# A change to a kernel

A Trainium2 kernel in raw Bass. Each change is traced through the code before it is run; then its result is given, and at the end why.

## The inputs

The reference program's inputs, by name, type and shape:

~~~text
x: float32 [2, 512, 128]
ctx_1024: float32 [2, 77, 128]
g_xattn: float32 [4]
g_ffn: float32 [4]
L0_xattn_Wq: float32 [128, 128]
L0_xattn_Wk: float32 [128, 128]
L0_xattn_Wv: float32 [128, 128]
L0_xattn_Wp: float32 [128, 128]
L0_xattn_focusing_factor: float32 []
L0_ffn_norm_weight: float32 [128]
L0_ffn_router_weight: float32 [16, 128]
L0_ffn_router_bias: float32 [16]
L0_ffn_fc1_weight: float32 [16, 512, 128]
L0_ffn_fc1_bias: float32 [16, 512]
L0_ffn_fc2_weight: float32 [16, 128, 512]
L0_ffn_fc2_bias: float32 [16, 128]
L1_xattn_Wq: float32 [128, 128]
L1_xattn_Wk: float32 [128, 128]
L1_xattn_Wv: float32 [128, 128]
L1_xattn_Wo: float32 [128, 128]
L1_xattn_pre_g: float32 [128]
L1_xattn_pre_b: float32 [128]
L1_xattn_ln_g: float32 [128]
L1_xattn_ln_b: float32 [128]
L1_ffn_Wq: float32 [128, 128]
L1_ffn_bq: float32 [128]
L1_ffn_Wk: float32 [128, 128]
L1_ffn_bk: float32 [128]
L1_ffn_Wv: float32 [128, 128]
L1_ffn_bv: float32 [128]
L1_ffn_Wo: float32 [128, 128]
L1_ffn_bo: float32 [128]
L1_ffn_Wg: float32 [128, 8]
L1_ffn_bg: float32 [8]
L1_ffn_W1: float32 [8, 128, 512]
L1_ffn_b1: float32 [8, 512]
L1_ffn_W2: float32 [8, 512, 128]
L1_ffn_b2: float32 [8, 128]
L1_ffn_g1: float32 [128]
L1_ffn_be1: float32 [128]
L1_ffn_g2: float32 [128]
L1_ffn_be2: float32 [128]
L2_xattn_W_q: float32 [128, 128]
L2_xattn_W_k: float32 [128, 128]
L2_xattn_W_v: float32 [128, 128]
L2_xattn_W_o: float32 [128, 128]
L2_xattn_b_o: float32 [128]
L2_ffn_router_w: float32 [128, 9]
L2_ffn_router_b: float32 [9]
L2_ffn_w1: float32 [8, 128, 512]
L2_ffn_w2: float32 [8, 512, 128]
L3_xattn_ln_gamma: float32 [128]
L3_xattn_ln_beta: float32 [128]
L3_xattn_w_q: float32 [128, 1024]
L3_xattn_w_kv: float32 [128, 2048]
L3_xattn_w_out: float32 [1024, 128]
L3_xattn_b_out: float32 [128]
L3_xattn_gate: float32 [1]
L3_ffn_w_router: float32 [128, 8]
L3_ffn_w1: float32 [8, 128, 512]
L3_ffn_b1: float32 [8, 512]
L3_ffn_w2: float32 [8, 512, 128]
L3_ffn_b2: float32 [8, 128]
~~~

## The kernel

This version passes the check below. Parts that the changes do not touch are left out, as marked.

~~~python
from contextlib import ExitStack
import numpy as np
import concourse.bass as bass
from concourse import mybir
F32 = mybir.dt.float32
BF16 = mybir.dt.bfloat16
U32 = mybir.dt.uint32
ALU = mybir.AluOpType
ACT = mybir.ActivationFunctionType
AX = mybir.AxisListType
P = 128
D = 128
B = 2
N = 512
T = B * N
NT = T // P
HT = NT // B
C = 77
F = 512
FC = F // P
SLOTS = 64
E0 = 16
E = 8
# ... lines 24 to 30 stand in the diff
CROSS_KEPT = 12000
UNITS0, QUERIES0, VW0 = {1: 0, 2: NT, 3: 3 * NT}, {1: 0, 2: B, 3: 2 * B}, {1: 0, 2: B, 3: 3 * B}
UPW = 2 * F + FC
BLOCKS = 15
ALL = B * BLOCKS
LATER = BLOCKS - E
LAST = 5
ROWS = BLOCKS * P + N
NEG = -3.0e38
W_PARTS = [("ctxT", B * C), ("L0_WqT", D), ("L0_WkT", D), ("L0_WvT", D), ("L0_WpT", D), ("L0_routerT", 32), ("router_b", 1),
           ("L1x_Wq", D), ("L1x_Wk", D), ("L1x_Wv", D), ("L1x_Wo", D),
           ("L1f_Wq", D), ("L1f_WqR", D), ("L1f_Wk", D), ("L1f_WkR", D), ("L1f_Wv", D), ("L1f_Wo", D),
           ("L1f_Wg", E), ("L2x_WqT", D), ("L2x_Wk", D), ("L2x_Wv", D), ("L2x_Wo", D), ("L2f_router", E + 1),
           ("L3x_wqT", 1024), ("L3x_wk", 1024), ("L3x_wv", 1024), ("L3x_wout", 1024), ("L3f_router", E),
           ("pre_g", 1), ("pre_b", 1), ("L3_gamma", 1), ("L3_beta", 1),
           ("norm_col", 1), ("bq", 1), ("bqR", 1), ("bk", 1), ("bkR", 1)]
R_PARTS = [("g_xattn", 4), ("g_ffn", 4), ("gate", 1), ("focus", 1), ("ln_g", D), ("ln_b", D),
           ("bv", D), ("bo", D), ("g1", D), ("be1", D), ("g2", D), ("be2", D), ("bg", E),
           ("L2_bo", D), ("L2_router_b", E + 1), ("b_out", D)]
C_PARTS = [("ident", P), ("mask16", 16), ("mask8", 8), ("mask2", 2), ("blocks", D), ("order8", 8), ("order9", 9),
           ("own16", 16), ("cos", N), ("sin", N), ("iota", SLOTS // 2), ("pairsel", PAIRS * P), ("earlier", P), ("same", P),
           ("tri", P // 2), ("ones16", P // 2), ("base8", E), ("over8", E), ("later", 7), ("spare", HT), ("last_id", LAST), ("count128", P), ("fills", 3)]
def columns(parts):
    at, out = 0, {}
    for name, n in parts:
        out[name] = (at, n)
        at += n
    return out, at
W_AT, W_COLS = columns(W_PARTS)
W_FIRST = W_AT["L1x_Wq"][0]
R_AT, R_COLS = columns(R_PARTS)
R_FIRST = R_AT["ln_g"][0]
C_AT, C_COLS = columns(C_PARTS)
C_FIRST = C_AT["cos"][0]
def shape_constants():
    c = np.zeros((P, C_COLS), np.float32)
    def put(name, a):
        at, n = C_AT[name]
        c[0:a.shape[0], at:at + n] = a
# ... lines 70 to 84 left out
    sel = np.zeros((E0, PAIRS, P))
    for pair in range(PAIRS):
        for m in range(P):
            sel[2 * pair + m // SLOTS, pair, m] = 1
# ... lines 89 to 91 left out
    put("pairsel", sel.reshape(E0, PAIRS * P))
# ... lines 93 to 96 left out
    slots = np.tile(1 + np.arange(SLOTS, dtype=np.float32), (P, 1)).view(np.uint32) >> 16
# ... lines 98 to 107 left out
def build(nc, wpack, rpack, cpack, ones_in, ctx_rows, x_in, up0, up, b_l0, b2_l1, b2_l3, scratch, rows, out):
    with ExitStack() as ctx:
        def sb(name, shape, dt=F32):
            return ctx.enter_context(nc.sbuf_tensor(name, shape, dt))
        sems = {}
        def sem(name):
            if name not in sems:
                sems[name] = ctx.enter_context(nc.semaphore(name))
            return sems[name]
        Wt = sb("Wt", [P, W_COLS])
        Rt = sb("Rt", [P, R_COLS])
        Ct = sb("Ct", [P, C_COLS])
        CX = sb("CX", [C, B, D])
        B0 = sb("B0", [E0, D])
        B2 = sb("B2", [E, 2, D])
        RINGW = sb("RINGW", [P, RING, UPW])
# ... lines 124 to 154 left out
        BIG = sb("BIG", [P, 22528])
        PS = ctx.enter_context(nc.psum_tensor("PS", [P, 8, 512], F32))
        def w(name, a=0, b=None):
            at, n = W_AT[name]
            return Wt[:, at + a:at + (n if b is None else b)]
        def r(name, rows=P):
            at, n = R_AT[name]
            return Rt[0:rows, at:at + n]
        def c(name, rows=P):
            at, n = C_AT[name]
            return Ct[0:rows, at:at + n]
        ident = c("ident")
        big_at = [0]
        def big(rows, cols, dt=F32):
            n = cols if dt == F32 else (cols + 1) // 2
            a = BIG[0:rows, big_at[0]:big_at[0] + n]
            big_at[0] += n
            assert big_at[0] <= 22528, big_at[0]
            return a if dt == F32 else a.bitcast(dt)
        big_at[0] = 0
        KF = big(C, B * D).rearrange("p (b d) -> p b d", b=B)
        FW = B * D + B * N
        FALL = [big(P, FW) for _ in range(2)]
        FPARTS = ((C, 0, B * D), (P, B * D, B * D + N), (P, B * D + N, FW))
        FT = [[a[0:rows, lo:hi] for a in FALL] for rows, lo, hi in FPARTS]
        FR = [big(P, FW, BF16).rearrange("p (a f) -> p a f", f=D) for _ in range(4)]
        VA = big(C, B * (D + 2)).rearrange("p (b d) -> p b d", b=B)
        KVM = big(P, B * (D + 16)).rearrange("p (b d) -> p b d", b=B)
        QF = big(P, T).rearrange("p (t d) -> p t d", t=NT)
        QT = big(P, T)
        big_at[0] = 0
        LG, LW, ONESR = (big(P, T // 4) for _ in range(3))
        OVER, EVEN, OVERC, EVENC = (big(P, T // 4) for _ in range(4))
        TOP = big(P, SLOTS)
        TOPS = big(E0, 4 * SLOTS)
        M8 = big(E0, 8)
        BOUND, TOTALS = big(P, 1), big(P, 2)
        S0 = big(P, NT * T, BF16).rearrange("p (t s) -> p t s", t=NT)
        S0T = big(P, PAIRS * T, BF16).rearrange("p (q t) -> p q t", q=PAIRS)
        XP = big(P, NT * 3 * D, BF16).rearrange("p (t i d) -> p t i d", t=NT, i=3)
        WP = big(P, NT * 48, BF16).rearrange("p (t i e) -> p t i e", t=NT, i=3)
        XET = YT
# ... lines 197 to 202 stand in the diff
            vt = [big(P, B * units * UW).rearrange("p (b u w) -> p b u w", b=B, u=units) for _ in range(2 if k == 3 else 1)]
            raw = [big(P, chunks * B * C).rearrange("p (c b k) -> p c b k", c=chunks, b=B) for _ in range(2)]
            end = big_at[0]
            if k > 1:
                big_at[0] = CROSS_KEPT
            kt = big(P, B * heads * C).rearrange("p (b h k) -> p b h k", b=B, h=heads)
            vw = big(P, B * units * UW).rearrange("p (b u i d) -> p b u i d", b=B, u=units, i=UB)
            if k == 1:
                big_at[0] = 0
            sc = [big(P, UW) for _ in range(4)]
            pt = [big(P, UW) for _ in range(3)]
            x = dict(vt=vt, raw=raw, kt=kt, vw=vw, sc=sc, pt=pt)
            if k > 1:
                assert end <= CROSS_KEPT
# ... lines 217 to 222 stand in the diff
        QS = big(75, 16 * T, BF16).rearrange("p (h t) -> p h t", h=16)
        KS = big(75, 16 * T, BF16).rearrange("p (h t) -> p h t", h=16)
        VS = big(P, NT * 16 * 32).rearrange("p (t h d) -> p t h d", t=NT, h=16)
        flat_acc = ACC[:, :, :].rearrange("p t d -> p (t d)")
        PIE = [RINGW[:, j, 0:512].bitcast(BF16) for j in range(6)]
        PR = [a[:, n * N:(n + 1) * N] for a in (YT[:, :], flat_acc) for n in (0, 1)] + [big(P, N) for _ in range(4)]
        TURNED = [RG[:, :], RK[:, :]]
        flat_y = Y[:, :, :].rearrange("p t d -> p (t d)")
        PARTS = [[RG[:, :], flat_y[:, 0:N], flat_y[:, N:2 * N]], [RK[:, :], YT[:, 0:N], YT[:, N:2 * N]]]
        JUNK = [TMP[:, :], flat_y[:, 0:N], flat_y[:, N:2 * N]]
        def high(a):
            return a.bitcast(BF16).rearrange("p (n i) -> p n i", i=2)[:, :, 1]
        def big_from(at, rows, cols):
            big_at[0] = at
            return big(rows, cols)
        big_at[0] = 1024
        XT = [big(P, FC * P) for _ in range(2)]
        HBLK = [big(P, FC * P).rearrange("p (c s) -> p c s", c=FC) for _ in range(2)]
        YS = [YT[:, n * D:(n + 1) * D] for n in range(4)]
        XS1 = big_from(7000, P, BLOCKS * D).rearrange("p (n d) -> p n d", n=BLOCKS)
        XS2 = big_from(21504, P, LATER * D).rearrange("p (n d) -> p n d", n=LATER)
        PLACED = [ACC[:, 0:HT, :], ACC[:, HT:NT, :], Y[:, 0:HT, :], YT[:, N:2 * N].rearrange("p (e r) -> p e r", e=HT)]
        SGR = big_from(12000, P, 4 * N)
# ... lines 246 to 249 left out
        YG = {kb: big_from(at, P, HT * 2 * D).rearrange("p (t i d) -> p t i d", t=HT, i=2) for kb, at in YG_AT.items()}
        def rows_in(k, lo, hi):
            if k == 1:
                return XS1[:, lo:hi, :]
            return Y[:, lo:hi, :] if hi <= E else XS2[:, lo - E:hi - E, :]
# ... lines 255 to 279 left out
        FS = sb("FS", [P, 3, 12])
        MPB = sb("MPB", [P, HT, 3, 4], BF16)
        def bc(ap, n, axis):
            a = ap.unsqueeze(axis)
            shape = list(a.shape)
            shape[axis] = n
            return a.to_broadcast(shape)
# ... lines 287 to 290 left out
        ROUTE = [Route(b) for b in range(B)]
# ... lines 292 to 294 left out
            return range(4 * (g % 4), min(4 * (g % 4) + 4, BLOCKS))
        def routed(k):
            return E + 1 if k == 2 else E
        def route(k, b):
            return B * (k - 1) + b
        ROUTER = {1: "L1f_Wg", 2: "L2f_router", 3: "L3f_router"}
        GATED = {1: 0, 3: B}
        TURN_AT, LOGITS_AT, RANK_AT = {1: 1, 2: 0, 3: 0}, {1: 3, 2: 1, 3: 1}, {1: 6, 2: 4, 3: 4}
        COMB_AT = {1: (8, 12), 3: (15, 19)}
        PREPARE_AT, SCORED_AT = {1: (9,), 2: (4, 6, 8)}, {1: (14, 16, 18), 2: (10, 12, 14)}
        VW_AT, NEXT_AT = {1: (19, 21, 23, 25), 2: (16, 18, 20, 22)}, {1: 27, 2: 25}
        RETURN_AT, ROWS_AT = {1: (20, 22, 24, 25), 2: (21, 23, 24), 3: (23,)}, {1: 11, 2: 15, 3: 15}
        LATER_TURN = {1: 2, 4: 12, 5: 17}
        SPLIT_AT, SHARES_AT = 9, 14
        OWN_NORMS = 4
        SCORED0 = {2: 0, 3: 3}
        NORM_OF = {(2, 1): 16, (2, 0): 17, (3, 1): 20, (3, 0): 21}
        APPLY_STEP, BIAS_STEP = {2: 6, 3: 6}, 10
        def turn_at(k, g):
            if k > 1 and g in LATER_TURN:
                return LATER_TURN[g]
            first = BLOCKS * (g // 4) + group_of(g).start
            before = BLOCKS * ((g - 1) // 4) + group_of(g - 1).start
            return max(before, first - 4) + (k == 1 and g == 4)
# ... lines 319 to 333 stand in the diff
        QK_BANKS = ((0, 2), (6, 0))
        LAST_MAX = [(5, 3), (5, 4), (5, 5), (5, 6), (5, 7), (6, 0), (6, 1), (6, 2)]
        AHEAD = 4
        def MAX_AHEAD(g, p):
            if g == 0:
                units = range(AHEAD + 2 * p, AHEAD + 2 * p + 2) if p < 4 else range(AHEAD + 4 + p, AHEAD + 5 + p)
                return [(1 + i // 8, i % 8) for i in units]
            if (g, p) in LAST_MAX:
                return [(7, LAST_MAX.index((g, p)))]
            return [(g + 2, p)] if g < 5 else []
        HOOK_AT = {1: 0, 2: 3, 3: 3}
        TURN_STEP = {1: 2, 2: 7, 3: 7}
        QUERY_STEP = 3
        HALF_STEP = 13
        class Steps:
            def __init__(self, eng, s):
                self.eng, self.s, self.n, self.told = eng, s, 0, {}
            def do(self, ins):
                ins.then_inc(self.s, 1)
                self.n += 1
                self.eng.wait_ge(self.s, self.n)
            def settle(self, name):
                self.told[name] = self.told.get(name, 0) + 1
                self.eng.wait_ge(sem(name), self.told[name])
            def counted(self, name, n):
                self.told[name] += n
            def mark(self, ins):
                ins.then_inc(self.s, 1)
                self.n += 1
                return self.n
            def until(self, count):
                self.eng.wait_ge(self.s, count)
        FOCUS_AT = {"ln": 0, "sum": 3, "exp": 6, "scaled": 9}
        L0_AT = {"kv": 0, "q": 1, "sums": 3, "y": 5, "o": 7, "logits": 9}
        block = ctx.enter_context(nc.Block())
# ... lines 369 to 390 stand in the diff
            def spill(b, which):
                blocks = scratch[which].rearrange("(i j p) t -> i j p t", i=3, j=3)
                for n in range(3):
                    if b == 0:
                        sp.wait_ge(sem("packed"), 3 * which + n + 1)
                    to = blocks[:, n] if which == 0 else blocks[n]
                    src = PIE[3 * which + n][:, cols(b)].unsqueeze(1).to_broadcast([P, 3, N])
                    sp.dma_start(to[:, :, cols(b)].rearrange("r p t -> p r t"), src).then_inc(sem(f"spilled{b}_{which}"), 16)
            def stack(b, which, heads, signal):
                rows = scratch[which].rearrange("(r h) t -> r h t", h=16)
                for lo, hi in ((0, 64), (64, 72)):
                    sp.dma_start((QS, KS)[which][lo:hi, heads, cols(b)], rows[lo:hi, heads, cols(b)]).then_inc(sem(signal), 16)
            first, rest, every = slice(0, 4), slice(4, 16), slice(0, 16)
            sp.wait_ge(sem("scattered"), 2)
            sp.dma_start(KS[72:75, :, :].rearrange("p h t -> p (h t)").bitcast(F32), ones_in).then_inc(sem("ones_stacked"), 16)
            for which in range(2):
                spill(0, which)
            for which in range(2):
                sp.wait_ge(sem(f"spilled0_{which}"), 16 * 3)
                stack(0, which, first, "stacked_first")
            for which in range(2):
                stack(0, which, rest, "stacked_rest")
            for which in range(2):
                sp.wait_ge(sem("late_pieces"), which + 1)
                spill(1, which)
            for g in range(8):
                sp.wait_ge(sem("max_rows"), g + 1)
                b, h0 = g // 4, 4 * (g % 4)
                sp.dma_start(QS[72:75, h0:h0 + 4, cols(b)], MT[g % 2]).then_inc(sem(f"max_stacked{g % 2}"), 16)
                if g == 0:
                    for which in range(2):
                        sp.wait_ge(sem(f"spilled1_{which}"), 16 * 3)
                        stack(1, which, every, "stacked_second")
            def load_block(n):
                k, b, i = n // ALL + 1, n % ALL // BLOCKS, n % BLOCKS
                if i < E:
                    src = up[E * (k - 1) + i]
                else:
                    if i == E:
                        sp.wait_ge(sem("experts_known"), route(k, b) + 1)
                    chosen = ROUTE[b].expert_int[0:1, i - E:i - E + 1]
                    src = up[sp.value_load(chosen, min_val=0, max_val=E - 1) + E * (k - 1)]
                if n >= RING:
# ... lines 434 to 440 stand in the diff
                if k == 1:
                    sp.wait_ge(sem("scores"), P)
                if b:
                    sp.wait_ge(sem("rows_turned"), 8 * (k - 1) + 4)
                for n, (lo, hi) in enumerate(((0, 4), (4, 8), (8, BLOCKS))):
                    if k > 1 and n == 0:
                        continue
                    src = rows[b][lo * P:hi * P, :].rearrange("(n p) d -> p n d", p=P)
                    sp.dma_start(rows_in(k, lo, hi), src).then_inc(sem(f"rows_loaded{b}_{n}"), 16)
            for n in range(RING):
                load_block(n)
            for k in (1, 2, 3):
                load_rows(k, 0)
                for i in range(ALL):
                    n = ALL * (k - 1) + i
                    if i == ROWS_AT[k]:
                        load_rows(k, 1)
                    if k == 3 and i == SPLIT_AT + 1:
                        sp.wait_ge(sem("slots_sent"), 1)
                        sp.dma_start(rows[1][BLOCKS * P:BLOCKS * P + 16, :].rearrange("r (p n) -> (r p) n", n=16), ROUTE[1].sent)\
                            .then_inc(sem("slots_stored"), 16)
                    if k == 3 and i == SPLIT_AT + 3:
                        sp.wait_ge(sem("slots_stored"), 16)
                        every = rows[1][BLOCKS * P:BLOCKS * P + 16, :].rearrange("(o r) p -> o (r p)", o=1)
                        sp.dma_start(SGR, every.to_broadcast([P, 4 * N])).then_inc(sem("slots_spread"), 16)
                    if n >= 3 * ALL - LAST:
                        continue
# ... lines 468 to 470 left out
                    if i + RING < ALL:
                        load_block(n + RING)
                if k < 3:
                    sp.wait_ge(sem("returned1"), 16 * HT * k)
                    sp.wait_ge(sem("returned1_late"), 16 * HT * k)
                    for n in range(ALL * k, ALL * k + RING):
# ... lines 477 to 482 left out
        def _(pool):
# ... lines 484 to 519 left out
            def cross_setup(k, heads, chunks):
                x = CROSS[k]
                for ch in range(chunks):
                    hs = slice(2 * ch, 2 * ch + 2) if chunks > 1 else slice(0, heads)
                    n = hs.stop - hs.start
                    mask = c({2: "mask2", 8: "mask8", 16: "mask16"}[n])
                    pool.wait_ge(sem("x_kv_raw"), (k - 1) + ch // 3 + 1)
                    for b in range(B):
                        if k < 3:
                            nc.gpsimd.tensor_tensor(x["kt"][:, b, hs, :], bc(x["raw"][0][:, ch, b, :], n, 1), bc(mask, C, 2), ALU.mult)
                        units = [(hs.start // 8, hs)] if n == 2 else [(u, slice(8 * u, 8 * u + 8)) for u in range(heads // 8)]
                        for u, part in units:
                            m = part.stop - part.start
                            at = (part.start - 8 * u) * C
                            dst = x["vt"][ch % len(x["vt"])][:, b, u, at:at + m * C].rearrange("p (h k) -> p h k", h=m)
                            ins = nc.gpsimd.tensor_tensor(dst, bc(x["raw"][1][:, ch, b, :], m, 1),
                                                          bc(mask[:, part.start - hs.start:part.stop - hs.start], C, 2), ALU.mult)
                ins.then_inc(sem("x_kv_masked"), 1)
            def cross_units(k, heads):
# ... lines 539 to 541 left out
                for u in range(NT * heads // 8):
# ... lines 543 to 546 left out
                    if k > 1 and u < OWN_NORMS:
                        continue
# ... lines 549 to 555 left out
            def pads(k):
                for n, s in enumerate(CROSS[k]["sc"]):
                    ins = nc.gpsimd.memset(s[:, UK:UW], 0.0)
                ins.then_inc(sem("pads_ready"), 1)
            def dispatch(k, b, t):
                for i in range(2):
                    at = bass.IndirectOffsetOnAxis(ap=ROUTE[b].slot_int[:, i, t:t + 1], axis=0)
                    nc.gpsimd.indirect_dma_start(rows[b], at, XH[:, HT * b + t, :], None).then_inc(sem(f"dispatched{b}"), 16)
# ... lines 564 to 579 left out
            def bring(k, b):
# ... lines 581 to 584 left out
                for n in range(2 * HT):
                    t, i = n // 2, n % 2
                    at = bass.IndirectOffsetOnAxis(ap=slots[:, i, t:t + 1], axis=0)
                    landed = sem("returned1_late" if b and t >= HT // 2 else f"returned{b}")
                    nc.gpsimd.indirect_dma_start(YG[k, b][:, t, i, :], None, rows[b], at).then_inc(landed, 16)
# ... lines 590 to 649 left out
        def _(act):
# ... lines 651 to 653 left out
            at = R_AT["g_xattn"][0]
            nc.scalar.activation(TG[:, :], Rt[:, at:at + 9], ACT.Tanh).then_inc(sem("tg_ready"), 1)
            nc.scalar.activation(OT[:, 0:1], c("order8")[:, 0:1], ACT.Ln)
            turns = [0]
            def transposed(b, dst, scale=None, bias=None, bank=None):
# ... lines 659 to 663 left out
                else:
                    ins = nc.scalar.activation(dst[:, cols(b)], src, ACT.Identity, bias=bias, scale=scale)
                ins.then_inc(sem("tr_ready"), 1)
            def cross_raw(k, r, chunks):
                x = CROSS[k]
                lo, hi = 3 * r, min(3 * r + 3, chunks)
                act.wait_ge(sem("x_kv_done"), (k - 1) + r + 1)
                for i in range(2):
                    src = PS[:, 6 + i, 0:(hi - lo) * B * C].rearrange("p (c b k) -> p c b k", c=hi - lo, b=B)
                    ins = nc.scalar.activation(x["raw"][i][:, lo:hi, :, :], src, ACT.Copy)
                ins.then_inc(sem("x_kv_raw"), 1)
            def cross_scored(k, r, scale):
# ... lines 676 to 678 left out
                for i in range(2):
                    if k == 2:
                        lo, hi = 462 * (2 * r + i), min(462 * (2 * r + i) + 462, B * 16 * C)
                        ins = nc.scalar.activation(kt[:, lo:hi], PS[:, 6 + i, 0:hi - lo], ACT.Copy, scale=scale)
                        continue
                    lo, n = 3 * r, min(3, 8 - 3 * r)
                    src = PS[:, 6 + i, 0:n * B * C].rearrange("p (h b k) -> p h b k", h=n, b=B)
                    turned_keys = x["kt"].rearrange("p b (h i) k -> p i h b k", i=2)
                    ins = nc.scalar.activation(turned_keys[:, i, lo:lo + n, :, :], src, ACT.Copy, scale=scale)
# ... lines 688 to 695 left out
            def cross_tiles(k, heads, chunks, scale, turn_in):
# ... lines 697 to 701 left out
                def apply(b):
                    act.wait_ge(sem("ln_rstd"), NORM_OF[k, b])
                    for t in range(HT * b, HT * b + HT):
                        ins = nc.scalar.activation(XH[:, t, :], X[:, t, :], ACT.Identity, bias=SHIFT[:, t:t + 1], scale=RS[:, t, 0:1])
# ... lines 706 to 709 left out
                for s in range(units + 3):
                    if s < units:
# ... lines 712 to 716 left out
                        for h in range(4, 8):
                            e = a[:, h * C:(h + 1) * C]
                            raw = e if k == 1 else PS[:, 2 * (s % 2) + 1, (h - 4) * C:(h - 3) * C]
                            ins = nc.scalar.activation(e, raw, ACT.Exp, bias=NTOP[:, s % 2, h:h + 1],
                                                       accum_out=REC[:, s % 4, h:h + 1])
                        ins.then_inc(sem("x_s_exp"), 1)
                    if s >= 3:
# ... lines 724 to 726 left out
                        for n, (lo, hi) in enumerate(((0, 3), (3, 5))):
                            act.wait_ge(sem("x_p_turned"), 2 * UNITS0[k] + 2 * u + n + 1)
                            nc.scalar.activation(x["pt"][u % 3][:, lo * P:hi * P], PS[:, 4 + n, 0:(hi - lo) * P], ACT.Copy)\
# ... lines 730 to 746 left out
            def focus_ln(fi, rows, groups):
                t1, t2 = FT[fi]
                act.wait_ge(sem("focus_abs"), fi + 1)
                st.do(nc.scalar.activation(t1, t2, ACT.Ln, bias=SM[0:rows, 63:64]))
                nc.scalar.activation(t1, t1, ACT.Identity, scale=r("focus", rows)).then_inc(sem("focus_done"), 1)
            def focus_exp(fi, rows, groups):
# ... lines 753 to 755 left out
                for g in range(groups):
                    ins = nc.scalar.activation(t2[:, g * D:(g + 1) * D], t1[:, g * D:(g + 1) * D], ACT.Exp,
                                               bias=FS[0:rows, fi, 4 + g:5 + g], accum_out=FS[0:rows, fi, 8 + g:9 + g])
# ... lines 759 to 791 left out
            for b in range(B):
                act.wait_ge(sem("l0_products"), L0_AT["logits"] + b + 1)
                quads = slice(64 * b, 64 * b + 64)
                nc.scalar.activation(LG[quads, :], PS[quads, b, 0:T // 4], ACT.Identity, bias=w("router_b")[quads, :])\
                    .then_inc(sem("l0_logits_ready"), 1)
            def router_exp(k, n):
                act.wait_ge(sem("router_shifted"), k + 1)
                nc.scalar.activation(GM[:, :, 0:n], GL[:, :, 0:n], ACT.Exp).then_inc(sem("router_exp"), 1)
            act.wait_ge(sem("ctx_turned"), 1)
            nc.scalar.activation(CTXN[:, :], PS[:, 5, 0:B * C], ACT.Identity, bias=w("pre_b"), scale=w("pre_g"))\
                .then_inc(sem("ctxn_ready"), 1)
            router_exp(0, E0)
            cross_raw(1, 0, 1)
            for n in range(2):
                act.wait_ge(sem("gathered"), n + 1)
                nc.scalar.activation(XET[:, cols(n)], PS[:, 4 + n, :], ACT.Identity, scale=w("norm_col")).then_inc(sem("gathered_ready"), 1)
            def slots_out(q):
                act.wait_ge(sem("slots_turned"), q + 1)
                nc.scalar.activation(S0T[:, q, :], PS[:, 4 + q % 2, :].bitcast(BF16), ACT.Copy)\
                    .then_inc(sem("slots_turned_ready"), 1)
            for q in range(PAIRS):
                act.wait_ge(sem("l0_hidden"), q + 1)
                if q >= 2:
                    act.wait_ge(sem("expert_used"), 2 * q - 2)
# ... lines 816 to 822 stand in the diff
                if q:
                    slots_out(q - 1)
                if 0 <= q - VALUES_AT - 1 < B:
                    cross_vw(1, q - VALUES_AT - 1, 1)
            slots_out(PAIRS - 1)
            def blocks(k, func):
                base = ALL * (k - 1)
                def rows_out(g):
                    act.wait_ge(sem("rows_turned"), 8 * (k - 1) + g + 1)
                    w = len(group_of(g)) * P
                    nc.scalar.activation(XT[g % 2][:, 0:w], PS[:, 0, 0:w], ACT.Copy).then_inc(sem("rows_turned_ready"), 1)
                def placed_out(b):
                    act.wait_ge(sem("half_placed"), placed(k, b) + 1)
                    nc.scalar.activation(XT[0][:, 0:2 * P], PS[:, 0, 0:2 * P], ACT.Copy).then_inc(sem("half_ready"), 1)
                    act.wait_ge(sem("rows_turned"), 8 * (k - 1) + 4 * b + 1)
                    nc.scalar.activation(XT[0][:, 2 * P:4 * P], PS[:, 5, 0:2 * P], ACT.Copy).then_inc(sem("rows_turned_ready"), 1)
                if k > 1:
                    placed_out(0)
                else:
                    rows_out(0)
                for n in range(ALL):
                    act.wait_ge(sem("block_hidden"), base + n + 1)
                    if k == 2:
                        ins = nc.scalar.activation(HBLK[n % 2].rearrange("p c s -> p (c s)"), PS[:, 1 + n % 2, :], func)
                    else:
                        for ch in range(FC):
                            ins = nc.scalar.activation(HBLK[n % 2][:, ch, :], PS[:, 1 + n % 2, ch * P:(ch + 1) * P], func,
                                                       bias=RINGW[:, ring_slot(base + n), 2 * F + ch:2 * F + ch + 1])
# ... lines 851 to 921 left out
        def _(dve):
# ... lines 923 to 925 left out
            dve.wait_ge(sem("x_loaded"), 16)
# ... lines 927 to 952 left out
            def count_larger(val, n, order, between=None):
                R, S, even, odd = FR
                blocks_of, heads = val.shape[1] // D, D // n
# ... lines 956 to 993 left out
            for b in range(B):
                st.do(v.bn_stats(ST6[0:C, b, :], CX[:, b, :]))
# ... lines 996 to 999 left out
            for b in range(B):
                ins = v.tensor_scalar(CTXH[:, b, :], CX[:, b, :], SM[0:C, 32 + 2 * b:33 + 2 * b],
# ... lines 1002 to 1022 left out
            def keep(fi, dst):
                rows, lo, hi = FPARTS[fi]
                kept = FR[0][0:rows, lo // D:hi // D, :]
# ... lines 1026 to 1091 left out
            for n in range(SLOTS // 8):
                top = TOP[:, 8 * n:8 * n + 8]
                st.do(v.max(top, src))
                if n < SLOTS // 8 - 1:
                    st.do(v.match_replace(LW, top, src, NEG))
                src = LW
            for q in range(4):
                ins = v.tensor_copy(TOPS.rearrange("e (n q i) -> e q n i", q=4, i=8)[:, q],
                                    TOP[32 * q:32 * q + E0, :].rearrange("e (n i) -> e n i", i=8))
            ins.then_inc(sem("lists_ready"), 1)
            st.settle("lists_ready")
            for n in range(SLOTS // 8):
                heads = TOPS[:, 0:32 * (n + 1)]
                st.do(v.max(M8[:, :], heads))
                if n < SLOTS // 8 - 1:
                    st.do(v.match_replace(heads, M8[:, :], heads, NEG))
            for q in range(4):
                ins = v.tensor_copy(BOUND[32 * q:32 * q + E0, :], M8[:, 7:8])
# ... lines 1110 to 1120 left out
            v.scalar_tensor_tensor(out=LW, in0=EVEN, scalar=SLOTS + 0.5, in1=EVEN, op0=ALU.is_lt, op1=ALU.mult)\
# ... lines 1122 to 1124 left out
            places = PS[:, 3, 0:2 * P].rearrange("p (h q e) -> p q h e", h=2, q=4)[:, :, :, 0:E0]
            twice = TMP2[:, 0:NT * E0].bitcast(BF16).rearrange("p (t e j) -> p t e j", t=NT, j=2)
# ... lines 1127 to 1130 left out
            for t in range(NT):
                slots = c("iota").bitcast(BF16).rearrange("p (s j) -> p s j", j=2)
                v.tensor_tensor(S0[:, t, :].rearrange("p (e s j) -> p e s j", e=E0, j=2), bc(slots, E0, 1),
                                bc(twice[:, t], SLOTS // 2, 2), ALU.is_equal).then_inc(sem("slots_ready"), 1)
                st.settle("slots_ready")
            dve.wait_ge(sem("l0_logits_turned"), 1)
            router(0, E0, PS[:, 2, 0:2 * P].rearrange("p (h q e) -> p q h e", h=2, q=4)[:, :, :, 0:E0])
# ... lines 1138 to 1141 left out
            st.do(v.tensor_tensor(GS[:, :, :], GS[:, :, :], bc(G2[:, :], E0, 2), ALU.mult))
# ... lines 1143 to 1146 left out
            own = c("mask2").unsqueeze(1).unsqueeze(1).to_broadcast([P, PAIRS, 3, 2])
# ... lines 1148 to 1150 left out
            for q in range(PAIRS):
                dve.wait_ge(sem("expert_used"), 2 * q + 2)
# ... lines 1153 to 1164 left out
            def attended_bias(k, b):
                bias = r({2: "L2_bo", 3: "b_out"}[k])
                st.do(v.tensor_tensor(X[:, half(b), :], X[:, half(b), :], bc(bias, HT, 1), ALU.add))
            def cross_tiles(k, heads, tail, before):
# ... lines 1169 to 1171 left out
                for s in range(units + 6):
# ... lines 1173 to 1176 left out
                    if k > 1 and s == HALF_STEP:
                        ln_stats(0, X, True)
                        assert norms[0] == NORM_OF[k, 0]
# ... lines 1180 to 1366 left out
            def blocks(k, after):
                base = ALL * (k - 1)
                for i in range(ALL):
                    n = base + i
# ... lines 1371 to 1417 left out
            for b in range(B):
                dve.wait_ge(sem("qk_done"), 2 * b + 1)
                for which in range(2):
# ... lines 1421 to 1427 left out
                    if b:
# ... lines 1429 to 1431 left out
                        continue
# ... lines 1433 to 1502 left out
            def out_add(b):
# ... lines 1504 to 1514 left out
                assert not shift or norms[0] == NORM_OF[2, 1]
# ... lines 1516 to 1523 left out
            def level2_out(b):
# ... lines 1525 to 1527 left out
                assert b == 0 or norms[0] == NORM_OF[3, 1]
# ... lines 1529 to 1549 left out
        def _(pe):
# ... lines 1551 to 1566 left out
            def cross_kv(k, r, chunks, wk, wv, keys):
                lo, hi = 3 * r, min(3 * r + 3, chunks)
                if r:
                    pe.wait_ge(sem("x_kv_raw"), (k - 1) + r)
                for ch in range(lo, hi):
                    at = (ch - lo) * B * C
                    mm(PS[:, 6, at:at + B * C], wk[:, ch * D:(ch + 1) * D], keys, start=True, stop=True)
                    ins = mm(PS[:, 7, at:at + B * C], wv[:, ch * D:(ch + 1) * D], w("ctxT"), start=True, stop=True)
                ins.then_inc(sem("x_kv_done"), 1)
            def cross_scored(k, r, wq):
# ... lines 1577 to 1580 left out
                    pe.wait_ge(sem("x_kv_raw"), (k - 1) + (1 if k < 3 else 3))
# ... lines 1582 to 1584 left out
                for i in range(2):
                    if k == 2:
                        lo, hi = 462 * (2 * r + i), min(462 * (2 * r + i) + 462, B * 16 * C)
                        ins = mm(PS[:, 6 + i, 0:hi - lo], wq, kt[:, lo:hi], start=True, stop=True)
                        continue
                    rows = slice(64 * i, 64 * i + 64)
                    for ch in range(3 * r, min(3 * r + 3, 8)):
                        at = (ch - 3 * r) * B * C
                        ins = mm(PS[:, 6 + i, at:at + B * C], wq[rows, ch * D:(ch + 1) * D],
                                 x["raw"][0][rows, ch, :, :].rearrange("p b k -> p (b k)"), start=True, stop=True)
                ins.then_inc(sem("x_scored_done"), 1)
            def cross_vw(k, n, units, wo):
# ... lines 1597 to 1602 left out
                    pe.wait_ge(sem("x_kv_raw"), (k - 1) + (1 if k < 3 else 3))
                else:
                    pe.wait_ge(sem("x_vw_ready"), VW0[k] + n)
                for i in range(UB):
                    out_i = PS[:, 6, i * D:(i + 1) * D] if i < 3 else PS[:, 7, (i - 3) * D:(i - 2) * D]
                    if k < 3:
                        ins = mm(out_i, x["vt"][0][:, b, u, i * P:(i + 1) * P], wo, start=True, stop=True)
                        continue
                    pairs = sorted({min(i * P // (2 * C), 3), min((i * P + P - 1) // (2 * C), 3)})
                    for pair in pairs:
                        ch = 4 * u + pair
                        ins = mm(out_i, x["vt"][ch % 2][:, b, u, i * P:(i + 1) * P], wo[:, ch * D:(ch + 1) * D],
# ... lines 1615 to 1692 left out
            def half_ranks(k, b):
                pe.wait_ge(sem("picked"), route(k, b) + 1)
                both = ROUTE[b].both
                for t in range(HT + 1):
                    at = PS[:, route_bank(k, b), 64 + t * E:64 + (t + 1) * E]
                    for t2 in range(min(t + 1, HT)):
                        ins = mm(at, TRI if t2 == t else ONES16, both[:, t2, :], start=(t2 == 0), stop=(t2 == min(t, HT - 1)))
                ins.then_inc(sem("ranked"), 1)
            def blocks(k, m, norms, next_m=None, next_norm=None):
                base = ALL * (k - 1)
                def rows_turn(g):
                    b, at = g // 4, group_of(g)
                    if at.start in (0, 4, 8):
                        pe.wait_ge(sem(f"rows_loaded{b}_{at.start // 4}"), 16 * k)
                    if g:
                        pe.wait_ge(sem("rows_turned_ready"), 8 * (k - 1) + g)
                    for n, i in enumerate(at):
                        ins = tp(PS[:, 0, n * P:(n + 1) * P], rows_in(k, i, i + 1)[:, 0, :], ident)
                    ins.then_inc(sem("rows_turned"), 1)
                def direct_rows(b):
                    if b:
                        pe.wait_ge(sem("rows_turned_ready"), 8 * (k - 1) + 4 * b)
                    for half in range(2):
                        for t in range(HT):
                            pe.wait_ge(sem("rows_placed"), HT * placed(k, b) + t + 1)
                            places = PLACED[t][:, 2 * half:2 * half + 2, :].rearrange("p e r -> p (e r)")
                            ins = mm(PS[:, (0, 5)[half], 0:2 * P], XH[:, HT * b + t, :], places, start=(t == 0), stop=(t == HT - 1))
                        ins.then_inc(sem(("half_placed", "rows_turned")[half]), 1)
# ... lines 1721 to 1727 stand in the diff
                        pe.wait_ge(sem("rows_turned_ready"), 8 * (k - 1) + g + 1)
                    if base + n >= 2:
                        pe.wait_ge(sem("block_gelu"), base + n - 1)
                    for ch in range(FC):
                        ins = mm(PS[:, 1 + n % 2, ch * P:(ch + 1) * P], RINGW[:, ring_slot(base + n), ch * P:(ch + 1) * P],
                                 XT[g % 2][:, (i % 4) * P:(i % 4 + 1) * P], start=True, stop=True)
                    ins.then_inc(sem("block_hidden"), 1)
                def second(n):
                    pe.wait_ge(sem("block_gelu"), base + n + 1)
                    if base + n >= 2:
                        pe.wait_ge(sem("block_copied"), base + n - 1)
                    for ch in range(FC):
                        ins = mm(PS[:, 3 + n % 2, 0:D], HBLK[n % 2][:, ch, :],
                                 RINGW[:, ring_slot(base + n), F + ch * D:F + (ch + 1) * D], start=(ch == 0), stop=(ch == FC - 1))
                    ins.then_inc(sem("block_out"), 1)
                def add_last(n):
                    j = n - (ALL - LAST)
                    pe.wait_ge(sem("last_placed"), j + 1)
                    pe.wait_ge(sem("block_copied"), base + n + 1)
                    for t in range(HT):
                        ins = mm(PS[:, 7, t * D:(t + 1) * D], SL[:, j, t * P:(t + 1) * P], YS[(base + n) % 4],
                                 start=(j == 0 and t == 0), stop=(j == LAST - 1 and t == HT - 1))
                    ins.then_inc(sem("last_added"), 1)
# ... lines 1751 to 1858 left out
            mm(PS[:, 3, 509:510], c("same"), TOTALS[:, 0:1], start=False, stop=True).then_inc(sem("totals_summed"), 1)
            keep_busy(0, 3)
            pe.wait_ge(sem("places_ready"), 1)
            for h in range(2):
                ins = tp(PS[:, 3, h * P:(h + 1) * P], LW[:, h * P:(h + 1) * P], ident)
            ins.then_inc(sem("places_turned"), 1)
            keep_busy(0, 1)
            pe.wait_ge(sem("xp_ready"), 1)
            for t in range(NT):
                pe.wait_ge(sem("slots_ready"), t + 1)
                for n in range(2):
                    for i in range(3):
                        ins = mm(PS[:, 4 + n, :], XP[:, t, i, :], S0[:, t, cols(n)], start=(t == 0 and i == 0),
                                 stop=(t == NT - 1 and i == 2))
                    if t == NT - 1:
                        ins.then_inc(sem("gathered"), 1)
            pe.wait_ge(sem("idb_ready"), 1)
            pe.wait_ge(sem("gathered_ready"), 2)
            def slots_turn(q):
                if q >= 2:
                    pe.wait_ge(sem("slots_turned_ready"), q - 1)
                for t in range(NT):
                    ins = tp(PS[:, 4 + q % 2, :].bitcast(BF16)[:, t * P:(t + 1) * P], S0[:, t, q * P:(q + 1) * P], IDB[:, :])
                ins.then_inc(sem("slots_turned"), 1)
# ... lines 1883 to 1892 stand in the diff
                y = 3 - q % 2
                pe.wait_ge(sem("l0_hidden_ready"), q + 1)
                if q >= 2:
                    pe.wait_ge(sem("yp_ready"), q - 1)
                sel = c("pairsel", E0)[:, q * P:(q + 1) * P]
                mm(PS[:, y, 0:D], sel, B0[:, 0:D], start=True, stop=False)
                for ch in range(FC):
# ... lines 1900 to 1906 stand in the diff
                pe.wait_ge(sem("x_kv_raw"), 1)
                for q in range(PAIRS):
                    for t in range(NT):
                        ins = mm(PS[:, 7, 6 * q:6 * q + 6], S0[:, t, q * P:(q + 1) * P], WP[:, t, :, 2 * q:2 * q + 2],
                                 start=(t == 0), stop=(t == NT - 1))
                ins.then_inc(sem("shares_gathered"), 1)
            hidden0(0)
            for q in range(PAIRS):
                if q + 1 < PAIRS:
                    if q >= 1:
                        pe.wait_ge(sem("l0_hidden_ready"), q)
                    hidden0(q + 1)
                slots_turn(q)
                second0(q)
                if q == 1:
                    gather_shares()
                if 0 <= q - VALUES_AT < B:
                    cross_vw(1, q - VALUES_AT, 1, ident)
            pe.wait_ge(sem("slots_turned_ready"), PAIRS)
            for b in range(B):
                for q in range(PAIRS):
                    pe.wait_ge(sem("yp_ready"), q + 1)
                    for j in range(HT):
                        t = HT * b + j
# ... lines 1931 to 1941 left out
            for b in range(B):
                turn(6, b, XH, "xh_ready", 6 + b + 1)
                turned(6, b)
                for which, names in enumerate((("L1f_Wq", "L1f_WqR"), ("L1f_Wk", "L1f_WkR"))):
                    if b and which:
                        pe.wait_ge(sem("parted"), 1)
                    for n, name in enumerate(names):
# ... lines 1949 to 2065 left out
def kernel(**inputs):
# ... lines 2067 to 2071 left out
    def chunked(m):
        return m.reshape(-1, P, m.shape[1]).transpose(1, 0, 2).reshape(P, -1)
# ... lines 2074 to 2099 left out
    def experts(w1, w2, b1):
        n = w1.shape[0]
        second = w2.reshape(n, FC, P, D).transpose(0, 2, 1, 3).reshape(n, P, FC * D)
        return np.concatenate([w1, second, b1.reshape(n, FC, P).transpose(0, 2, 1)], 2)
    arrays = {
        "wpack": np.concatenate([parts[n] for n, _ in W_PARTS], 1),
        "rpack": np.concatenate([rows[n] for n, _ in R_PARTS])[None],
        "cpack": shape_constants(),
        "ones": np.full((3, 16 * T // 2), 0x3F803F80, np.uint32).view(np.float32),
        "ctx_rows": a["ctx_1024"].transpose(1, 0, 2),
        "x": a["x"].reshape(NT, P, D).transpose(1, 0, 2),
        "up0": experts(a["L0_ffn_fc1_weight"].transpose(0, 2, 1), a["L0_ffn_fc2_weight"].transpose(0, 2, 1),
                       a["L0_ffn_fc1_bias"]),
        "up": np.concatenate([experts(a["L1_ffn_W1"], a["L1_ffn_W2"], a["L1_ffn_b1"]),
                              experts(a["L2_ffn_w1"], a["L2_ffn_w2"], np.zeros((E, F), np.float32)),
# ... lines 2115 to 2120 left out
    t = {n: nc.dram_tensor(n, x.shape, F32, kind="ExternalInput").ap() for n, x in arrays.items()}
    out = nc.dram_tensor("out", (P, NT, D), F32, kind="ExternalOutput").ap()
    scratch = nc.dram_tensor("scratch", (2, 72 * 16, T), BF16).ap()
    rows = [nc.dram_tensor(f"rows{b}", (ROWS, D), F32).ap() for b in range(B)]
    build(nc, t["wpack"], t["rpack"], t["cpack"], t["ones"], t["ctx_rows"], t["x"], t["up0"], t["up"], t["b_l0"],
# ... lines 2126 to 2128 left out
~~~

## The check

Each version is built for the chip and then run in the instruction-level simulator with its race detector on. The run must end, and the outputs must be finite and agree with the reference within bounds. A version can fail by a data race, a semaphore race, a deadlock, NaN or inf, wrong values, a read of memory that it has not written, or a refusal by the build. The simulator fills memory that was never written with NaN and refuses most reads of bytes that still belong to an earlier tile.

## Change 1, to the kernel above

~~~diff
--- before.py
+++ after.py
@@ -24,7 +24,8 @@
 PAIRS = E0 // 2
 KEEP = 5
 EPS = 1e-5
-RING = 6
+RING = 7
+EARLY = 3
 UB = 5
 UW = UB * P
 UK = 8 * C
@@ -197,6 +198,8 @@
         GSL = big(P, PAIRS)
         HST = [XH[:, n * HT:n * HT + HT, :] for n in range(B)]
         YP = big(P, PAIRS * 3 * D, BF16).rearrange("p (q i d) -> p q i d", q=PAIRS, i=3)
+        l0_end = big_at[0]
+        assert l0_end + 2 * UPW <= 16592
         def cross_buffers(at, tiles_at, k, heads, chunks):
             units = heads // 8
             big_at[0] = at
@@ -217,6 +220,11 @@
             else:
                 x["qc"] = big(P, T).rearrange("p (b n) -> p b n", b=B)
             return x
+        EARLY0 = {RING + j: BIG[:, at:at + UPW] for j, at in enumerate((l0_end, l0_end + UPW, BIG.shape[1] - UPW))}
+        def expert0(n):
+            if n in EARLY0:
+                return EARLY0[n]
+            return RINGW[:, (n if n < RING else n - EARLY) % RING, :]
         CROSS = {1: cross_buffers(16592, 0, 1, 8, 1), 2: cross_buffers(FC * N * 2, 0, 2, 16, 1),
                  3: cross_buffers(FC * N * 2, 0, 3, 16, 8)}
         big_at[0] = 0
@@ -319,15 +327,19 @@
         def placed(k, b):
             return B * (k - 2) + b
         def ring_slot(n):
-            return (E0 + n) % RING
+            return (E0 - EARLY + n) % RING
+        def expert0_ready(eng, n):
+            if n in EARLY0:
+                eng.wait_ge(sem("early_loaded"), 16 * 3)
+            else:
+                expert_ready(eng, n if n < RING else n - EARLY)
         def tiles(bank):
             return PS[:, bank, :].rearrange("p (t d) -> p t d", t=HT)
         def expert_ready(eng, n):
             eng.wait_ge(sem(f"expert_loaded{n % RING}"), 16 * (n // RING + 1))
         def inputs_ready(eng):
-            for name in ("x_loaded", "consts_loaded", "weights_loaded"):
-                eng.wait_ge(sem(name), 16)
-            eng.wait_ge(sem("rows_loaded"), 16 * 2)
+            eng.wait_ge(sem("x_loaded"), 16)
+            eng.wait_ge(sem("inputs_loaded"), 16 * 4)
         def rest_ready(eng):
             eng.wait_ge(sem("rest_loaded"), 16 * 6)
         VALUES_AT = 4
@@ -369,22 +381,23 @@
         @block.sync
         def _(sp):
             sp.dma_start(X[:, :, :], x_in).then_inc(sem("x_loaded"), 16)
-            sp.dma_start(Ct[:, 0:C_FIRST], cpack[:, 0:C_FIRST]).then_inc(sem("consts_loaded"), 16)
-            sp.dma_start(Wt[:, 0:W_FIRST], wpack[:, 0:W_FIRST]).then_inc(sem("weights_loaded"), 16)
-            sp.dma_start(CX[:, :, :], ctx_rows).then_inc(sem("rows_loaded"), 16)
-            sp.dma_start(Rt[:, 0:R_FIRST], rpack[:, 0:R_FIRST].to_broadcast([P, R_FIRST])).then_inc(sem("rows_loaded"), 16)
+            sp.dma_start(Ct[:, 0:C_FIRST], cpack[:, 0:C_FIRST]).then_inc(sem("inputs_loaded"), 16)
+            sp.dma_start(Wt[:, 0:W_FIRST], wpack[:, 0:W_FIRST]).then_inc(sem("inputs_loaded"), 16)
+            sp.dma_start(CX[:, :, :], ctx_rows).then_inc(sem("inputs_loaded"), 16)
+            sp.dma_start(Rt[:, 0:R_FIRST], rpack[:, 0:R_FIRST].to_broadcast([P, R_FIRST])).then_inc(sem("inputs_loaded"), 16)
             sp.dma_start(B0[:, :], b_l0).then_inc(sem("rest_loaded"), 16)
             sp.dma_start(B2[:, 0, :], b2_l1).then_inc(sem("rest_loaded"), 16)
             sp.dma_start(B2[:, 1, :], b2_l3).then_inc(sem("rest_loaded"), 16)
             sp.dma_start(Ct[:, C_FIRST:], cpack[:, C_FIRST:]).then_inc(sem("rest_loaded"), 16)
             sp.dma_start(Rt[:, R_FIRST:], rpack[:, R_FIRST:].to_broadcast([P, R_COLS - R_FIRST])).then_inc(sem("rest_loaded"), 16)
             sp.dma_start(Wt[:, W_FIRST:], wpack[:, W_FIRST:]).then_inc(sem("rest_loaded"), 16)
-            def load_experts(lo, hi):
-                for n in range(lo, hi):
-                    if n >= RING:
-                        sp.wait_ge(sem("expert_used"), n - RING + 1)
-                    sp.dma_start(RINGW[:, n % RING, :], up0[n] if n < E0 else up[n - E0]).then_inc(sem(f"expert_loaded{n % RING}"), 16)
-            load_experts(0, E0)
+            for n in range(E0):
+                if n in EARLY0:
+                    sp.dma_start(expert0(n), up0[n]).then_inc(sem("early_loaded"), 16)
+                    continue
+                if n >= RING:
+                    sp.wait_ge(sem("expert_used"), n - EARLY - RING + 1)
+                sp.dma_start(expert0(n), up0[n]).then_inc(sem(f"expert_loaded{(n if n < RING else n - EARLY) % RING}"), 16)
             for b in range(B):
                 fill = up0.rearrange("e p n -> (e p) n")[0:ROWS * D // (2 * F), 0:2 * F]
                 sp.dma_start(rows[b].rearrange("(r a) d -> r (a d)", a=2 * F // D), fill).then_inc(sem("rows_filled"), 16)
@@ -434,7 +447,7 @@
                     sp.wait_ge(sem("block_out"), n - RING + 1)
                 else:
                     sp.wait_ge(sem("expert_used"), E0)
-                r = E0 + n
+                r = E0 - EARLY + n
                 sp.dma_start(RINGW[:, r % RING, :], src).then_inc(sem(f"expert_loaded{r % RING}"), 16)
             def load_rows(k, b):
                 sp.wait_ge(sem(f"dispatched{b}"), 16 * 2 * HT * k)
@@ -816,7 +829,7 @@
                 for j in range(2):
                     for ch in range(FC):
                         at = ch * P + j * SLOTS
-                        bias = RINGW[:, (2 * q + j) % RING, 2 * F + ch:2 * F + ch + 1]
+                        bias = expert0(2 * q + j)[:, 2 * F + ch:2 * F + ch + 1]
                         ins = nc.scalar.activation(HST[q % 2][:, ch, j * SLOTS:(j + 1) * SLOTS],
                                                    PS[:, q % 2, at:at + SLOTS], ACT.Gelu, bias=bias)
                 ins.then_inc(sem("l0_hidden_ready"), 1)
@@ -1721,7 +1734,7 @@
                 def first(n):
                     b, i = n // BLOCKS, n % BLOCKS
                     g = 4 * b + i // 4
-                    expert_ready(pe, E0 + base + n)
+                    expert_ready(pe, E0 - EARLY + base + n)
                     if k > 1 and i < 2:
                         pe.wait_ge(sem("half_ready"), placed(k, b) + 1)
                     else:
@@ -1883,10 +1896,10 @@
             def hidden0(q):
                 for j in range(2):
                     n = 2 * q + j
-                    expert_ready(pe, n)
+                    expert0_ready(pe, n)
                     for ch in range(FC):
                         at = ch * P + j * SLOTS
-                        ins = mm(PS[:, q % 2, at:at + SLOTS], RINGW[:, n % RING, ch * P:(ch + 1) * P],
+                        ins = mm(PS[:, q % 2, at:at + SLOTS], expert0(n)[:, ch * P:(ch + 1) * P],
                                  XET[:, n * SLOTS:(n + 1) * SLOTS], start=True, stop=True)
                 ins.then_inc(sem("l0_hidden"), 1)
             def second0(q):
@@ -1900,7 +1913,7 @@
                     for j in range(2):
                         n = 2 * q + j
                         ins = mm(PS[64 * j:64 * j + 64, y, 0:D], HST[q % 2][:, ch, j * SLOTS:(j + 1) * SLOTS],
-                                 RINGW[:, n % RING, F + ch * D:F + (ch + 1) * D], start=False, stop=(ch == FC - 1))
+                                 expert0(n)[:, F + ch * D:F + (ch + 1) * D], start=False, stop=(ch == FC - 1))
                 ins.then_inc(sem("expert_used"), 2)
             def gather_shares():
                 pe.wait_ge(sem("shares_ready"), 1)
~~~

### Trace

1. The diff, hunk by hunk.
 - `RING` 6→7, new `EARLY = 3`: `RINGW` gains a slot.
 - `l0_end` and an assert on the BIG cursor after `YP`.
 - `EARLY0`, `expert0`: experts 7, 8, 9 live in BIG.
 - `ring_slot` is offset by `EARLY`; `expert0_ready` is new; `inputs_ready` waits on one merged semaphore.
 - SP: four input loads increment `inputs_loaded`; the expert loop replaces `load_experts`.
 - `load_block`: `r = E0 - EARLY + n`.
 - ACT: the gelu bias comes from `expert0`.
 - PE: `first`, `hidden0` and `second0` use the new names.

2. Where do the early slots lie? The layout restarts at 0. `LG, LW, ONESR` and four more of 256 give 1792. `TOP` 64 gives 1856, `TOPS` 256 gives 2112, `M8` 8 gives 2120, and `BOUND`, `TOTALS` give 2123. `S0` 4096 gives 6219, `S0T` 4096 gives 10315, `XP` 1536 gives 11851, `WP` 192 gives 12043, `GSL` 8 gives 12051, `YP` 1536 gives 13587. So `l0_end` = 13587. UPW = 1028, and 13587 + 2056 = 15643, under 16592, so the assert holds. Expert 7 is at 13587, expert 8 at 14615, and expert 9 at 22528 − 1028 = 21500, ending at 22528.

3. Does an earlier or concurrent user share these columns? The early loads carry no wait, so anything live from the start matters. The first attention layout runs `KF` 256, `FALL` 2560, `FR` 2560, `VA` 260, `KVM` 288, `QF` 1024, `QT` 1024 and ends at 7972. `cross_buffers(16592, 0, 1, 8, 1)`: `vt` 1280 to 17872, `raw` 308 to 18180, `kt` 1232 to 19412, `vw` 1280 to 20692. Its `sc` and `pt` restart at 0 and take 4480, and even a `qc` of 1024 after them ends at 5504. Nothing printed touches 13587–15643 or 21500–22528 in level 0.

4. Who overwrites them later, and is that ordered after the last reads? `KS` spans 8192–16384, `VS` reaches 20480, and the tail of `PR` is 20480–22528. The first `KS` write is the SP load of ones, behind `sp.wait_ge(sem("scattered"), 2)`. The scatter on PE waits `yp_ready` for every q up to 8 and comes in program order after all `second0` calls, and the experts are last read at q = 4. The Trainium skill states that matmuls start and complete in program order, so a signal that follows the scatter covers those reads. The line that increments `scattered` is left out. ACT's bias reads are covered by `pe.wait_ge(sem("l0_hidden_ready"), q + 1)`. `PR`, `SGR` and `XS2` serve stages that depend on level 0's output. This is ordered by the printed waits, given the name `scattered`.

5. Are the early loads awaited in full? Three loads of 16 go to `early_loaded`, and PE waits `16 * 3` before expert 7 (q = 3), 8 and 9 (q = 4). The Trainium skill warns that a partial count over DMAs sharing a semaphore does not say which one landed; this wait takes the whole total, and nothing else increments it. ACT reads only after `l0_hidden`, which PE raises after that wait.

6. Ring for level 0. Experts 0–6 go to slots 0–6, and each wait is 16. Expert 10: r = 7, slot 0, load behind `expert_used` ≥ 10 − 3 − 7 + 1 = 1, which is met at 2, after q = 0 used experts 0 and 1. Expert 12: slot 2, wait 3, met at 4 after q = 1 used expert 2. Expert 15: r = 12, slot 5, wait 6, met after q = 2 used expert 5. Readers wait 16·(7//7 + 1) = 32 for expert 10 on `expert_loaded0`, its second load. `expert0(10)` gives (10 − 3) % 7 = 0, the same slot. Loads 7–9 sit between on SP but wait for nothing, so no cycle forms. ACT needs expert 10's bias only at q = 5.

7. Ring for blocks. Block 0: r = 13, slot 6, which held expert 6 only; the reader waits 16·(13//7 + 1) = 32, the second increment. Block 1: r = 14, slot 0, the third load, 48. Blocks 0–6 cover slots 6, 0, …, 5, all behind `expert_used` ≥ 16. Block 7: r = 20, slot 6, behind `block_out` ≥ 1, so block 0 is finished. Block 89: r = 102, slot 4; its predecessor block 82 has r = 95, slot 4, and the wait is 83. `ring_slot(n)` = (13 + n) % 7 agrees.

8. Does `PIE` still get clear slots? It uses slots 0–5. SP waits `spilled1_` at g = 0, and `spilled0_` earlier, before the first `load_block`, so the spills' reads have landed. Slot 6 is not part of it.

9. Can the deeper prefetch deadlock SP? A block with i = 8 waits `experts_known`. Block 8 is now loaded at i = 1, after `load_rows(k, 0)` had already waited for dispatch. Block 23 is loaded at i = 16; `load_rows(k, 1)` is at 11 or 15, before it, and waits for `dispatched1`. The prefetch for the next level covers i = 0…6, below 8, so it needs no routing. The `continue` at n ≥ 85 skips no load, since the last load is issued at i = 22.

10. Merged inputs: x at 16 and four loads totalling 64 on `inputs_loaded`, waited at 64. Does anyone still wait on `consts_loaded`, `weights_loaded` or the bare `rows_loaded`? No printed line does; `rows_loaded{b}_{n}` are other names. The opening lines of ACT and DVE are left out. The number of semaphores stays level: three removed; `inputs_loaded`, `early_loaded` and `expert_loaded6` added.

11. Space: `RINGW` grows by 4112 bytes per partition. The total cannot be formed, since the declarations at lines 124 to 154 are left out. Operand shapes: `expert0(n)` is [P, 1028] in both branches, fp32, full partitions from 0, so the matmul weights and the [P, 1] bias slices remain legal.

12. Weighing: the riskiest access is the unguarded early load into BIG at 13587–15643 and 21500–22528. The column sums show no live owner, and the later `KS` write is closed by `sp.wait_ge(sem("scattered"), 2)`. The slot and count arithmetic agrees on first, middle and last trips. What remains is unseen: total SBUF and a stray wait on a removed name. The forecast is that it passes.

Verdict before the run: it passes the check (chance of passing: 82 in 100).

### Result

The version passed the check.

## Why change 1 passed

A near version failed with a data race:

~~~text
RaceCondition: Single-core race (core 0)
WRITE(BIG) without proper synchronization with prior op WRITE(BIG) that updates early_loaded1 to 48, but this WRITE only waited on early_loaded1 >= 0. The prior op is SDMA packets on HWDGE queue of SP (qSPDynamicHW) engines 0,1,2,3,4,5,6,7,8,9,10,11,12,13,14,15 (#22 on engine 0).
Prior Instruction I-74 :  SP DMACopy out=[dt.float32@BIG_set+18416:[[22528, 128], [1, 1028]]] in=[dt.float32@up0_set+1447424:[[1028, 128], [1, 1028]]] queue=qSPDynamicHW mode=Copy oob_is_err=True cce_op=AluOpType.bypass single_packet=False ant_dge_precooked=True  update:S[early_loaded1]+=16
[cut]
~~~

From that version to this one (the hunks that bear on the fault; 4 others are left out):

~~~diff
--- before.py
+++ after.py
@@ -220,8 +221,9 @@
                 x["qc"] = big(P, T).rearrange("p (b n) -> p b n", b=B)
             return x
-        EARLY0 = {n: BIG[:, at:at + UPW] for n, at in zip(range(RING, 2 * RING), [l0_end + j * UPW for j in range(2)]
-                                                         + [BIG.shape[1] - j * UPW for j in range(1, 5)])}
+        EARLY0 = {RING + j: BIG[:, at:at + UPW] for j, at in enumerate((l0_end, l0_end + UPW, BIG.shape[1] - UPW))}
         def expert0(n):
-            return EARLY0[n] if n in EARLY0 else RINGW[:, n % RING, :]
+            if n in EARLY0:
+                return EARLY0[n]
+            return RINGW[:, (n if n < RING else n - EARLY) % RING, :]
         CROSS = {1: cross_buffers(16592, 0, 1, 8, 1), 2: cross_buffers(FC * N * 2, 0, 2, 16, 1),
                  3: cross_buffers(FC * N * 2, 0, 3, 16, 8)}
@@ -392,9 +394,9 @@
             for n in range(E0):
                 if n in EARLY0:
-                    sp.dma_start(expert0(n), up0[n]).then_inc(sem(f"early_loaded{(n - RING) // 3}"), 16)
+                    sp.dma_start(expert0(n), up0[n]).then_inc(sem("early_loaded"), 16)
                     continue
                 if n >= RING:
-                    sp.wait_ge(sem("expert_used"), n - 2 * RING + 1)
-                sp.dma_start(expert0(n), up0[n]).then_inc(sem(f"expert_loaded{n % RING}"), 16)
+                    sp.wait_ge(sem("expert_used"), n - EARLY - RING + 1)
+                sp.dma_start(expert0(n), up0[n]).then_inc(sem(f"expert_loaded{(n if n < RING else n - EARLY) % RING}"), 16)
             for b in range(B):
                 fill = up0.rearrange("e p n -> (e p) n")[0:ROWS * D // (2 * F), 0:2 * F]
~~~

The risk is that the early loads write `BIG` without any wait, so every slot must be free until its expert is read. Summing `CROSS[1]` from 16592: `vt` ends at 17872, `raw` at 18180, `kt` at 19412, `vw` at 20692. The line `enumerate((l0_end, l0_end + UPW, BIG.shape[1] - UPW))` puts the slots at 13587–15643 (below 16592) and 21500–22528 (above 20692), clear of those.

The near version had `RING = 6` and `[BIG.shape[1] - j * UPW for j in range(1, 5)]`, hence slots at 21500, 20472, 19444 and 18416. The last three belong to experts 9, 10 and 11, the `early_loaded1` group. The message names I-74, writing `BIG_set+18416` from `up0_set+1447424`; 1447424 = 11 × 128 × 1028, which is expert 11. Its slot, 18416–19444, covers most of `kt` and the start of `vw`. The message cuts off the later write; likely it is the level 1 fill of `kt`, by `nc.gpsimd.tensor_tensor(x["kt"]...`, whose printed wait is `x_kv_raw`, not `early_loaded1`.

The rule, from the message, is that two writes to the same bytes, the first by an SP load, need a wait between them that covers that load. This version keeps three slots, none over level 1's cross buffers.

On a chip. No chip run of this version is shown, and a pass in the simulator leaves that open.

The trace in hindsight. The forecast was right. Steps 2 and 3 decided it: the recounted sums, 13587, 15643, 20692 and 21500, all hold. The near version keeps the slots at 13587–15643 and 21500 and breaks only the bound of 20692, with its slots at 20472, 19444 and 18416. Step 4 is incomplete: its later writers omit `CROSS[2]`, whose `kt` (12000–14464) and `vw` (14464–17024) cover the first two early slots and whose `pt` ends at 21504, four columns into the third. The pass settles their order in the simulator. Step 4 also rested on the left-out increment of `scattered`, step 10 on the left-out openings of ACT and DVE, and step 11 on an SBUF total that cannot be formed; the result settles all three for this check.

To carry over. When a prefetch with no wait is placed in a shared buffer, sum the columns of every view live before its reads and confirm that the slots miss them all. Check the later views that cover those slots for a wait behind the last read.
